# A change to a kernel

A Trainium2 kernel in raw Bass. Each change is traced through the code before it is run; then its result is given, and at the end why.

## The inputs

From the reference program:

~~~python
kernel_name = 'mk_vit_tower_d1_tok_img4096_r4_6351e1'
~~~

The reference program's inputs, by name, type and shape:

~~~text
x: float32 [32, 128, 64, 2]
L0_tok_log_dt: float32 [128]
L0_tok_B: float32 [128, 64, 2]
L0_tok_inv_A_real: float32 [128, 64]
L0_tok_A_imag: float32 [128, 64]
L0_attn_weight: float32 [1024, 1024]
L0_attn_bias: float32 [1024]
L0_ffn_W: float32 [1024, 1024]
L0_ffn_b: float32 [1024]
L0_ffn_A: float32 [4, 8, 1024]
L0_ffn_Bm: float32 [4, 1024, 8]
L0_ffn_Wr: float32 [4, 1024]
~~~

## The kernel

This version passes the check below. Parts that the changes do not touch are left out, as marked.

~~~python
from contextlib import ExitStack
from math import factorial, log, pi
import concourse.bass as bass
from concourse import mybir
F32 = mybir.dt.float32
F32R = mybir.dt.float32r
F16 = mybir.dt.float16
BF16 = mybir.dt.bfloat16
U32 = mybir.dt.uint32
U16 = mybir.dt.uint16
ALU = mybir.AluOpType
ACT = mybir.ActivationFunctionType
AX = mybir.AxisListType
P = 128
C, H, N = 32, 128, 64
L = 1024
E, R = 4, 8
ER = E * R
G = ER + E
KB = L // P
HT = 8
TT = HT * C
# ... lines 23 to 25 left out
KL = 3 * ER + 2
HALF = L // 2
# ... lines 28 to 48 left out
WL = L // KA
# ... lines 50 to 57 left out
FIRST = 2
ACT_FROM = 6
A11, A12, S1, S2, S4, S3, A22 = range(7)
# ... lines 61 to 63 left out
T1, T3, T2, T4 = range(4)
# ... lines 65 to 68 left out
def program(nc, x, log_dt, B, inv_A_real, A_imag, attn_w, attn_b, ffn_w, ffn_b, lora_a, lora_b,
            gate_w, out):
    with ExitStack() as ctx:
        def sb(name, shape, dt=F32):
            return ctx.enter_context(nc.sbuf_tensor(name, shape, dt))
        def sem(name):
            return ctx.enter_context(nc.semaphore(name))
        wa_hi = sb("wa_hi", [P, KB, L], F16)
        wa_lo = sb("wa_lo", [P, KB, L], F16)
        wf_hi = sb("wf_hi", [P, KB, L], F16)
# ... lines 79 to 117 left out
        form_sum = sb("form_sum", [P, HALF])
        form_tok = sb("form_tok", [P, 4, 2, HALF], F16)
        forms = sb("forms", [P, FORMS, HALF])
# ... lines 121 to 141 left out
        x_all = wf_hi[:, :, :].rearrange("p a b -> p (a b)").bitcast(F32)
# ... lines 143 to 147 left out
        last_again = [w[:, :, :].rearrange("p a b -> p (a b)").bitcast(F32)
                      .rearrange("p (a b) -> p a b", b=HALF)[:, 0:KB // 2, HALF // 2:HALF] for w in (wf_hi, wf_lo)]
# ... lines 150 to 163 left out
            return forms[:, f, :].bitcast(F16).rearrange("p (s k t) -> p s k t", s=2, k=KB // 2)[:, part, :, :]
        def form_rows(f):
            return {A11: xn[:, 0:HALF], A12: xn[:, HALF:L], A22: xn_b[:, HALF:L], S1: form_sum[:, :],
                    S2: xn_b[:, 0:HALF], S4: xn[:, HALF:L], S3: form_sum[:, :]}[f]
        def form_slot(f):
            return {A11: 0, A12: 1, A22: 2, S1: 3, S2: 0, S4: 1, S3: 3}[f]
        def again_rows(j):
            return last_again if j == 3 else again
        def again_half(j, a, column):
# ... lines 173 to 178 stand in the diff
            if f == T1:
                return params[:, HALF:L].bitcast(F16)
            return (residual[:, 1, 1, 0:HALF] if f == T4 and j == 3 else forms[:, 3 + f, :]).bitcast(F16)
        def sum_part(j, f, part):
            flat = sum_tok(j, f)[:, part * HALF:(part + 1) * HALF]
            return flat.rearrange("p (a b) -> p a b", b=HALF // 2) if j == 3 else flat
        ps_g1 = ctx.enter_context(nc.psum_tensor("ps_g1", [P, 2, HALF], F32))
        ps_g2 = ctx.enter_context(nc.psum_tensor("ps_g2", [P, 2, HALF], F32))
        ps_a = ctx.enter_context(nc.psum_tensor("ps_a", [P, 2, HALF], F32))
        ps_x = ctx.enter_context(nc.psum_tensor("ps_x", [P, HALF], F32))
        ps_p = ctx.enter_context(nc.psum_tensor("ps_p", [P, HALF], F32))
        def whole(ps):
            return ps[:, :, :].rearrange("p a b -> p (a b)")
        bank_a, bank_b, bank_c = ps_g2[:, 0, :], ps_g2[:, 1, :], ps_x[:, :]
# ... lines 193 to 229 left out
        s_round = sem("whole_turns_ready")
        s_frac = sem("turn_fractions_ready")
        s_decay = sem("decay_ready")
        s_sin = sem("sines_ready")
        s_u = sem("u_ready")
        s_u_hi, s_u_lo = sem("u_hi_ready"), sem("u_lo_ready")
        s_m_hi, s_m_lo = sem("m_hi_ready"), sem("m_lo_ready")
        s_x_all, s_x_squares = sem("all_x_loaded"), sem("x_squares_summed")
        s_m_top, s_m_scale = sem("m_bound_over_partitions"), sem("m_scale_step_done")
# ... lines 239 to 244 stand in the diff
        s_log1, s_log2 = sem("log_var1_ready"), sem("log_var2_ready")
        s_y1, s_y2 = sem("rstd_guess1_ready"), sem("rstd_guess2_ready")
        s_nw1, s_nw2 = sem("newton1_done"), sem("newton2_done")
        s_xn1, s_xn2 = sem("normalised1_ready"), sem("normalised2_ready")
        s_hi1, s_hi2 = sem("x1_hi_ready"), sem("x2_hi_ready")
        s_lo1, s_lo2 = sem("x1_lo_ready"), sem("x2_lo_ready")
        s_x1, s_x2 = sem("x1_transposed"), sem("x2_transposed")
        s_g1 = sem("attn_product_done")
        s_h2 = sem("h2_ready")
# ... lines 254 to 258 left out
        s_g2 = sem("ffn_product_done")
        s_result = sem("result_ready")
        s_out = [sem("result_stored_0"), sem("result_stored_1")]
        s_again, s_sum = sem("ffn_weight_rows_loaded_again"), sem("weight_sums_ready")
# ... lines 263 to 275 left out
        ffn_rows = ffn_w.rearrange("(j p) i -> j p i", p=P)
# ... lines 277 to 283 left out
        def attn_pieces(n):
            ps = (ps_g1, ps_g2, ps_g1, ps_g2, ps_g2, None)[n]
            if ps is None:
# ... lines 287 to 294 left out
        def ffn_columns(n, part):
            return (wf_hi, wf_lo)[part][:, :, (n - KB) * P:(n - KB + 1) * P]
# ... lines 297 to 346 left out
        def quadrant(p, i, o):
            return residual[:, p, i, o * HALF:(o + 1) * HALF]
# ... lines 349 to 354 left out
        def _(sp):
# ... lines 356 to 386 left out
            def turn_x1(t, i):
# ... lines 388 to 392 left out
                else:
                    at_least(sp, s_g1, 2 * t + i)
                sp.wait_ge(s_hi1, 2 * t + i + 1)
                sp.dma_start_transpose(x1_part(0, home), by_token(x1_tok[:, :], 0)).then_inc(s_x1, 16)
                sp.wait_ge(s_lo1, 2 * t + i + 1)
                sp.dma_start_transpose(x1_part(1, home), by_token(x1_tok[:, :], 1)).then_inc(s_x1, 16)
            def turn_lora(t, i):
                at_least(sp, s_g2, 2 * t + i)
# ... lines 401 to 405 left out
            def turn_x2(t, i):
                if (t, i) == (0, 1):
                    sp.wait_ge(s_g1, 2)
                at_least(sp, s_g2, 2 * t + i - 1)
# ... lines 410 to 413 left out
            def store_rows(t, i, p):
                for q in range(HS):
                    sp.dma_start(out_rows[HT * t + HS * i + q, :, :], residual[q * C:(q + 1) * C, p, i, :])\
                        .then_inc(s_out[i], 16)
            def store(t, i):
                sp.wait_ge(s_result, 2 * t + i + 1)
                store_rows(t, i, t % 2)
            def store_pair(t, i, p):
                sp.wait_ge(s_taken, EACH * (t - FIRST) + (5, 8)[i])
# ... lines 423 to 433 stand in the diff
                    sp.wait_ge(s_wf[0], 96)
                    sp.wait_ge(s_wf[1], 128)
                for f in chosen:
                    sp.wait_ge(s_sum_lo, 4 * j + f + 1)
                    sp.dma_start_transpose(
                        combined[:, f, :, :, j * P:(j + 1) * P].rearrange("p s k o -> p (s k) o"),
                        sum_tok(j, f)).then_inc(s_sum_t, 16)
            def turn_form(t, f, lowered, used):
                sp.wait_ge(s_form_lo, LOWERED * (t - FIRST) + lowered)
                if isinstance(t, int) and t == FIRST:
                    sp.wait_ge(s_g2, 2 * FIRST - 1 if f <= A12 else 2 * FIRST)
                    if f > S2:
                        sp.wait_ge(s_sum_t, 192 if f == A22 else 240)
# ... lines 447 to 454 left out
            def turn_second_forms(t):
                turn_form(t, S1, 3, 2)
                turn_form(t, A22, 2, 7)
# ... lines 458 to 460 left out
            def turn_pair_lora(t):
                if isinstance(t, int) and t == FIRST:
                    sp.wait_ge(s_g2, 2 * FIRST)
# ... lines 464 to 471 left out
            def load_weight(first, end):
                for n in range(first, end):
                    rows = attn_rows[n] if n < KB else ffn_rows[n - KB]
# ... lines 475 to 532 left out
            turn_sums(3, (T1, T3, T2))
            turn_second_forms(2)
            turn_third_forms(2)
            turn_sums(3, (T4,))
            def step(t, p, stored=True, loads=True, turns=True, third=True):
                if stored:
                    store_pair(t - 2, 1, p)
                if loads:
                    load_x(t + 2)
                if third:
                    turn_third_forms(t - 1)
                turn_x1(t, 1)
                turn_pair_lora(t - 1)
                turn_form(t - 1, S3, 6, 6)
                turn_first_forms(t)
                if turns:
                    turn_x1(t + 1, 0)
                if loads:
                    turn_x(t + 2)
                store_pair(t - 1, 0, 1 - p)
                turn_second_forms(t)
            step(3, 1, stored=False, third=False)
            for t in range(4, TILES - 2):
                step(t, t % 2)
            step(TILES - 2, 0, loads=False)
            step(TILES - 1, 1, loads=False, turns=False)
# ... lines 559 to 564 left out
            for o in range(2):
                sp.wait_ge(s_taken, EACH * tau + 7 + o)
                for q in range(HS if o == 0 else 2):
                    sp.dma_start(out_rows[HT * t + HS + q, :, o * HALF:(o + 1) * HALF],
                                 residual[q * C:(q + 1) * C, 1, 1, o * HALF:(o + 1) * HALF]).then_inc(s_out[1], 16)
# ... lines 570 to 572 left out
        def _(pe):
            def turn_x(T):
                pe.wait_ge(s_x, 64 * T + 64)
                at_least(pe, s_xt_sb, T)
                for part in range(2):
                    for i in range(SUB):
                        rows = x_raw[:, i, :, :].rearrange("p d (n r) -> p r (d n)", r=2)[:, part, :]
                        mm = pe.transpose(ps_x[:, part * TT + i * P:part * TT + (i + 1) * P], rows,
                                          ident[:, :])
                mm.then_inc(s_xt, 1)
            def s4(T, i):
                whole_words = isinstance(T, int) and 2 * T + i < WHOLE
                if whole_words:
                    pe.wait_ge(s_u, 2 * T + i + 1)
                    pe.wait_ge(s_m, 2 * T + i + 1)
                    products = ((m[:, :, :], turn[:, :, :]),)
                else:
                    pe.wait_ge(s_u_lo, 2 * T + i + 1 - WHOLE)
                    pe.wait_ge(s_m_lo, 2 * T + i + 1 - WHOLE)
                    products = [(m_split[:, i, a, :, :], u_split[:, i, b, :, :]) for a, b in ((0, 0), (0, 1), (1, 0))]
                at_least(pe, s_xn1, 2 * T + i)
                for a in range(KA):
                    for k, (stationary, moving) in enumerate(products):
                        for q in range(HS):
                            mm = pe.matmul(ps_a[q * C:(q + 1) * C, a // 2, (a % 2) * WL:(a % 2 + 1) * WL],
                                           stationary[:, q, a * C:(a + 1) * C], moving[:, q, :],
                                           start=k == 0, stop=k == len(products) - 1)
                mm.then_inc(s_s4, 1)
            def attn_part(t, i, ks, halves=(0, 1), ps=ps_g1):
                for k in ks:
                    for part, ws in ((0, wa_hi), (0, wa_lo), (1, wa_hi)):
                        for o in halves:
                            mm = pe.matmul(ps[:, o, :], x1_part(part, x1_home(t, i))[:, k, :], ws[:, k, o * HALF:(o + 1) * HALF],
                                           start=k == 0 and part == 0 and ws is wa_hi,
                                           stop=k == KB - 1 and part == 1)
                return mm
            def attn(t, i):
                pe.wait_ge(s_x1, 32 * (2 * t + i + 1))
                at_least(pe, s_h2, 2 * t + i)
                attn_part(t, i, range(KB)).then_inc(s_g1, 1)
            def add_squares(rows, ps, first, last):
                upper = rows.bitcast(BF16).rearrange("p (l s) -> p s l", s=2)[:, 1, :]
                for k in range(KB):
                    part = upper[:, k * P:(k + 1) * P]
                    mm = pe.matmul(ps, part, part, start=first and k == 0, stop=last and k == KB - 1)
                return mm
            def square_attn(first, end):
                for n in range(first, end):
                    pe.wait_ge(s_wload[n], 16)
                    mm = add_squares(raw_block(n), ps_g2[:, 0, 0:P], n == 0, n == KB - 1)
                if end == KB:
                    mm.then_inc(s_norm, 1)
# ... lines 625 to 631 left out
            def turn_weight(n):
                for ps, ks in attn_pieces(n):
                    for k in range(ks.start, ks.stop):
                        mm = pe.transpose(ps[:, (k - ks.start) * P:(k - ks.start + 1) * P],
                                          raw_block(n)[:, k * P:(k + 1) * P], ident[:, :])
                mm.then_inc(s_wt, 1)
            def project(t, i):
                pe.wait_ge(s_x2, 32 * (2 * t + i + 1))
                at_least(pe, s_proj_sum, 2 * (2 * t + i))
                x2_hi, x2_lo = x2_part(i, 0), x2_part(i, 1)
                for k in range(KB):
                    pe.matmul(ps_p[:, 0:2 * G], x2_hi[:, k, :], wg[:, k, :, :].rearrange("p a b -> p (a b)"),
                              start=k == 0, stop=False)
                    mm = pe.matmul(ps_p[:, 0:G], x2_lo[:, k, :], wg_hi[:, k, :], start=False, stop=k == KB - 1)
                mm.then_inc(s_proj, 1)
            def ffn_part(t, i, ks, halves=(0, 1)):
                if 0 in ks:
                    at_least(pe, s_result, 2 * t + i)
                x2_hi, x2_lo = x2_part(i, 0), x2_part(i, 1)
# ... lines 651 to 658 stand in the diff
                    mm = pe.matmul(ps_g2[:, o, :], lora_t[0:KL, :], lora_rows(o), start=False, stop=True)
                mm.then_inc(s_g2, 1)
            def turn_lora_a():
                pe.wait_ge(s_wg, 32)
                for k in range(KB):
                    mm = pe.transpose(ps_p[:, k * G:(k + 1) * G], wg_rows[:, k * P:(k + 1) * P], ident[0:G, 0:G])
                mm.then_inc(s_wg_t, 1)
            pe.wait_ge(s_const, 3)
            pe.wait_ge(s_pre_dve, EXPS + 1)
# ... lines 668 to 674 left out
            for first, dst, ready in ((0, ps_g1, PRE - 1), (N, ps_a, PRE)):
                pe.wait_ge(s_pre_dve, ready)
                for a in range(KA):
                    mm = pe.transpose(dst[:, 0, a * P:(a + 1) * P], qn[:, a, first:first + 2 * N], ident[:, :])
                mm.then_inc(s_pre_pe, 1)
# ... lines 680 to 687 left out
            s4(0, 0)
# ... lines 689 to 701 left out
            pe.wait_ge(s_x1, 32)
            attn_part(0, 0, range(0, 4), (0,))
            s4(0, 1)
            attn_part(0, 0, range(4, KB), (0,))
            pe.wait_ge(s_wlo, low_done(5))
            pe.wait_ge(s_wa_dma, 64)
            attn_part(0, 0, range(KB), (1,)).then_inc(s_g1, 1)
            turn_x(1)
            turn_lora_a()
            pe.wait_ge(s_x1, 64)
            attn_part(0, 1, range(0, 6), ps=ps_g2)
            attn_part(0, 1, range(6, KB), ps=ps_g2).then_inc(s_g1, 1)
            pe.wait_ge(s_wg_hi, 1)
            pe.wait_ge(s_wg_lo, 1)
            project(0, 0)
            s4(1, 0)
            pe.wait_ge(s_wf_0, 32)
            pe.wait_ge(s_wf[0], 96)
            pe.wait_ge(s_h2, 2)
            ffn_part(0, 0, range(0, 3), (0,))
            ffn_part(0, 0, range(3, KB), (0,))
            pe.wait_ge(s_wf[1], 128)
            ffn_part(0, 0, range(0, 3), (1,))
            ffn_part(0, 0, range(3, KB), (1,))
# ... lines 726 to 740 stand in the diff
                        mm = pe.matmul(bank, form_part(f, part)[:, k, :], weights(w, k),
                                       start=start and k == 0 and part == 0 and w == 0,
                                       stop=k == KB // 2 - 1 and part == 1, skip_group_check=True)
                return mm
            def add_lora(bank, i, o):
                return pe.matmul(bank, lora_t_pair[0:KL, i, :], lora_rows(o), start=False, stop=True,
                                 skip_group_check=True)
            def plain(row, column):
                def weights(w, k):
                    return (wf_hi, wf_lo)[w][:, KB // 2 * row + k, column * HALF:(column + 1) * HALF]
# ... lines 751 to 755 left out
            def project_pair(t):
                tau = t - FIRST
                for f in (A11, A12, S1, A22):
# ... lines 759 to 764 left out
                for i, first, second in ((0, A11, A12), (1, S1, A22)):
                    at = 2 * G * i
                    for f, rows in ((first, wg[:, 0:KB // 2, :, :]),
                                    (second, wg_diff[:, :, :, :] if i else wg[:, KB // 2:KB, :, :])):
                        for k in range(KB // 2):
# ... lines 770 to 772 left out
                            mm = pe.matmul(ps_p[:, at:at + G], form_part(f, 1)[:, k, :], rows[:, k, 0, :], start=False,
                                           stop=f == second and k == KB // 2 - 1)
                mm.then_inc(s_pair, 1)
# ... lines 776 to 782 left out
            def product_2(t):
                pe.wait_ge(s_form_t[A12], 16 * (t - FIRST) + 16)
                if not isinstance(t, int) or t > FIRST:
                    pe.wait_ge(s_taken, EACH * (t - FIRST) - 1)
                add_form(bank_b, A12, plain(1, 0), True)
            def product_5(t):
# ... lines 789 to 791 left out
                add_form(bank_c, S1, added(T1), True).then_inc(s_product, 1)
            def product_6(t):
# ... lines 794 to 797 left out
                add_form(bank_a, S2, added(T2), False).then_inc(s_product, 1)
# ... lines 799 to 802 left out
            def second_products(t, third=True):
# ... lines 804 to 811 left out
                add_form(bank_a, S3, added(T3), False).then_inc(s_product, 1)
                pe.wait_ge(s_form_t[A22], 16 * tau + 16)
# ... lines 814 to 816 left out
                add_form(bank_b, A22, added(T4), True)
# ... lines 818 to 821 left out
            def pair_step(t):
                s4(t, 1)
                last_lora(t - 2)
                attn(t, 0)
                project_pair(t - 1)
                product_1(t - 1)
                product_2(t - 1)
                product_5(t - 1)
                product_6(t - 1)
                if not isinstance(t, int) or t < TILES - 1:
                    s4(t + 1, 0)
                attn(t, 1)
# ... lines 834 to 854 stand in the diff
            t = TILES - 1
            pair_step(t)
            last_lora(t - 1)
            product_2(t)
            product_1(t)
            project_pair(t)
            product_5(t)
            product_6(t)
            second_products(t)
            last_lora(t)
        @block.scalar
        def _(act):
# ... lines 867 to 899 left out
            def sines(T, i):
                act.wait_ge(s_frac, 2 * T + i + 1)
                act.activation(turn[:, :, :], turn[:, :, :], ACT.Sin, scale=-BELOW_TWO_PI).then_inc(s_sin, 1)
                act.preload_act_table_set("natural_log_exp_and_others")
# ... lines 904 to 924 left out
            def high_1(T, i):
                J = 2 * T + i
                if by_act(T, i):
                    act.wait_ge(s_shift, J + 1 - ACT_FROM)
                    act.wait_ge(s_lo1, J)
# ... lines 930 to 932 left out
                at_least(act, s_x1, 32 * (2 * T + i))
                act.activation(by_token(x1_tok[:, :], 0), y[:, :], ACT.Copy).then_inc(s_hi1, 1)
            def high_2(t, i):
# ... lines 936 to 1002 left out
            sines(0, 0)
# ... lines 1004 to 1013 left out
            sines(0, 1)
# ... lines 1015 to 1031 left out
            high_2(0, 0)
            ffn_hi(15)
            sines(1, 0)
# ... lines 1035 to 1040 left out
            high_2(0, 1)
            decays(1, 1)
            high_1(1, 0)
            sines(1, 1)
# ... lines 1045 to 1052 left out
            def high_sums(j, chosen=(T1, T3, T2, T4)):
                if j == 0:
                    act.wait_ge(s_lbt, 16)
                for f in chosen:
                    act.wait_ge(s_sum, 4 * j + f + 1)
                    at_least(act, s_sum_t, 64 * j)
                    if j == 3 and f == T4:
# ... lines 1060 to 1071 left out
            def high_form(t, f, ready):
                tau = t - FIRST
                if f == A22:
                    act.wait_ge(s_xn2, 2 * t + 2)
                    if isinstance(t, int) and t == FIRST:
                        act.wait_ge(s_sum_lo, 12)
                    else:
                        act.wait_ge(s_form_t[A22], 16 * tau)
                else:
                    act.wait_ge(s_form, 4 * tau + ready)
                    if f == S1:
                        at_least(act, s_form_t[S3], 16 * tau)
                    else:
                        act.wait_ge(s_form_t[{S2: A11, S4: A12, S3: S1}[f]], 16 * tau + 16)
                act.activation(form_tok[:, form_slot(f), 0, :], form_rows(f), ACT.Copy).then_inc(s_form_hi, 1)
            def step(t, i, waves):
                n = after(t, i)
                square_1(*n)
                rstd_guess(*n, stat_1, s_ssq1, s_log1, s_y1, m_eps)
                if waves:
                    high_m(t + 1, i)
                high_1(*n)
                if waves:
                    sines(t + 1, i)
                square_2(t, i, t % 2)
                rstd_guess(t, i, stat_2, s_ssq2, s_log2, s_y2)
                gate_exp(*before(t, i))
                if waves:
                    high_u(t + 1, i)
                high_2(t, i)
# ... lines 1102 to 1104 left out
            def first_half(t, p, waves=True, paired=True, sums=False):
                square_1(t, 1)
                rstd_guess(t, 1, stat_1, s_ssq1, s_log1, s_y1, m_eps)
                if paired:
                    high_form(t - 1, S2, 2)
                    high_form(t - 1, S4, 3)
# ... lines 1111 to 1113 left out
                if waves:
                    sines(t + 1, 0)
# ... lines 1116 to 1124 left out
                if paired:
                    high_form(t - 1, S3, 4)
# ... lines 1127 to 1129 left out
            def second_half(t, p, waves=True, x=True):
                if waves:
# ... lines 1132 to 1135 left out
                    sines(t + 1, 1)
# ... lines 1137 to 1140 left out
                if waves:
                    high_u(t + 1, 1)
                high_form(t, A22, 0)
                high_form(t, S1, 1)
                if waves and x:
                    join_x(t + 2)
                    waves_ahead(t + 2, 0)
            def first_pair():
                square_1(3, 0)
                rstd_guess(3, 0, stat_1, s_ssq1, s_log1, s_y1, m_eps)
# ... lines 1151 to 1162 stand in the diff
                join_x(4)
                phases(4, 0)
                high_sums(3, (T4,))
                square_1(3, 1)
                rstd_guess(3, 1, stat_1, s_ssq1, s_log1, s_y1, m_eps)
                decays(4, 0)
                high_m(4, 0)
                high_1(3, 1)
                sines(4, 0)
# ... lines 1172 to 1176 left out
                high_form(2, S3, 4)
# ... lines 1178 to 1180 left out
            step(1, 0, True)
            high_sums(0)
            waves_ahead(2, 1)
            step(1, 1, True)
# ... lines 1185 to 1205 left out
            high_form(t, S2, 2)
            high_form(t, S4, 3)
            high_form(t, S3, 4)
            pair_exp(t)
            act.wait_ge(s_taken, EACH * (t - FIRST) + 8)
            for q in range(2, HS):
                act.dma_start(out_rows[HT * t + HS + q, :, HALF:L], residual[q * C:(q + 1) * C, 1, 1, HALF:L])\
                    .then_inc(s_out[1], 16)
        @block.gpsimd
        def _(pool):
# ... lines 1216 to 1235 left out
            pool.tensor_tensor(k_re, k_re, ga[:, 0, :], ALU.subtract).then_inc(s_pre_pool, 1)
# ... lines 1237 to 1247 left out
                    one, everywhere = top[:, 2:4], top[:, 4:6]
                pool.partition_all_reduce(everywhere, one, P, bass.bass_isa.ReduceOp.max).then_inc(s_wall, 1)
            pool.wait_ge(s_pre_dve, EXPS + 26)
            pool.wait_ge(s_x_squares, 1)
            pool.partition_all_reduce(m_top[:, 2:4], m_top[:, 0:2], P, bass.bass_isa.ReduceOp.max)\
                .then_inc(s_m_top, 1)
            top_over_partitions(0)
            top_over_partitions(1)
            pool.iota(standard[:, :], pattern=[[1, 1]], base=0, channel_multiplier=0,
# ... lines 1257 to 1268 stand in the diff
                tau = t - FIRST
                pool.wait_ge(s_xn2, 2 * t + 2)
                if not isinstance(t, int) or t > FIRST:
                    pool.wait_ge(s_form_lo, LOWERED * tau)
                pool.tensor_tensor(form_sum[:, :], xn_b[:, 0:HALF], xn_b[:, HALF:L], ALU.add).then_inc(s_form, 1)
            def add_other_forms(t, beside=True):
                tau = t - FIRST
                if beside and not (isinstance(t, int) and t == FIRST):
                    pool.wait_ge(s_s4, 2 * t + 4)
                pool.wait_ge(s_form, 4 * tau + 1)
                pool.tensor_tensor(xn_b[:, 0:HALF], form_sum[:, :], xn[:, 0:HALF], ALU.subtract).then_inc(s_form, 1)
                pool.wait_ge(s_form_lo, LOWERED * tau + 1)
                pool.wait_ge(s_form, 4 * tau + 2)
                pool.tensor_tensor(xn[:, HALF:L], xn[:, HALF:L], xn_b[:, 0:HALF], ALU.subtract).then_inc(s_form, 1)
                if beside:
# ... lines 1284 to 1290 stand in the diff
            with pool.Fori(FIRST + 1, TILES - 1) as t:
                add_first_form(t)
                add_other_forms(t)
            add_first_form(TILES - 1)
            add_other_forms(TILES - 1, beside=False)
        @block.vector
        def _(dve):
            done = [0]
            def link(op, *args, **kwargs):
# ... lines 1300 to 1304 left out
            def round_turns(T, i):
# ... lines 1306 to 1309 left out
                dve.tensor_scalar(turn[:, :, :], phase[:, :, :], MAGIC, MAGIC, ALU.add, ALU.subtract)\
                    .then_inc(s_round, 1)
                dve.wait_ge(s_round, J + 1)
                dve.tensor_tensor(turn[:, :, :], turn[:, :, :], phase[:, :, :], ALU.subtract).then_inc(s_frac, 1)
# ... lines 1314 to 1318 left out
            def low_u(T, i):
                dve.wait_ge(s_u_hi, 2 * T + i + 1 - WHOLE)
                dve.tensor_tensor(u_split[:, i, 1, :, :], turn[:, :, :], u_split[:, i, 0, :, :], ALU.subtract)\
                    .then_inc(s_u_lo, 1)
# ... lines 1323 to 1348 left out
            def make_m(T, i):
                J = 2 * T + i
                dve.wait_ge(s_xt_sb, T + 1)
                if isinstance(T, int):
                    at_least(dve, s_s4, min(J, WHOLE))
                    at_least(dve, s_m, J)
                for part, dst in enumerate((m, m_im)):
                    c = x_t[:, part, i * P:(i + 1) * P].rearrange("p (h c) -> p h c", h=HS)\
                        .unsqueeze(2).broadcast_to((P, HS, KA, C))
                    f = (q1, q2)[part][:, :, columns(T, i)].rearrange("p a h -> p h a")\
                        .unsqueeze(3).broadcast_to((P, HS, KA, C))
                    if isinstance(T, int) and J == 0:
                        dve.wait_ge(s_q, part + 1)
                    dve.tensor_tensor(dst[:, :, :].rearrange("p h (a c) -> p h a c", a=KA), c, f, ALU.mult)\
                        .then_inc(s_terms, 1)
                dve.wait_ge(s_terms, 2 * J + 2)
                dve.tensor_tensor(m[:, :, :], m[:, :, :], m_im[:, :, :], ALU.add).then_inc(s_m, 1)
            def low_m(T, i):
                dve.wait_ge(s_m_hi, 2 * T + i + 1 - WHOLE)
                dve.tensor_tensor(m_split[:, i, 1, :, :], m[:, :, :], m_split[:, i, 0, :, :], ALU.subtract)\
                    .then_inc(s_m_lo, 1)
            def keep_h(T, i):
                J = 2 * T + i
                dve.wait_ge(s_s4, J + 1)
                dve.scalar_tensor_tensor(out=h_tok[:, i, :], in0=whole(ps_a), scalar=m_unscale, in1=bias_bc[:, :],
                                         op0=ALU.mult, op1=ALU.add, accum_out=stat_1[:, 0:1]).then_inc(s_htok, 1)
                dve.wait_ge(s_htok, J + 1)
                dve.tensor_scalar(stat_1[:, 1:2], stat_1[:, 0:1], m_mean, m_bias, ALU.mult, ALU.add)\
                    .then_inc(s_nm1, 1)
# ... lines 1378 to 1388 left out
            def normalise_1(T, i):
# ... lines 1390 to 1395 left out
                at_least(dve, s_lo1, J)
                dve.tensor_scalar(y[:, :], whole(ps_a), stat_1[:, 1:2], stat_1[:, 7:8],
                                  ALU.add, ALU.mult).then_inc(s_xn1, 1)
            def low_1(T, i):
                dve.wait_ge(s_hi1, 2 * T + i + 1)
                at_least(dve, s_x1, 32 * (2 * T + i))
                dve.tensor_tensor(by_token(x1_tok[:, :], 1), y[:, :], by_token(x1_tok[:, :], 0), ALU.subtract)\
                    .then_inc(s_lo1, 1)
            def keep_h2(t, i, p=0, ps=ps_g1):
                j = 2 * t + i
                dve.wait_ge(s_g1, j + 1)
                if isinstance(t, int) and (t, i) == (FIRST + 1, 1):
                    dve.wait_ge(s_sum_t, 256)
                if not isinstance(t, int) or t >= 2:
                    dve.wait_ge(s_out[i], 64 * (t - 1))
                dve.scalar_tensor_tensor(out=residual[:, p, i, :], in0=whole(ps), scalar=unscale[:, 0:1],
                                         in1=h_tok[:, i, :], op0=ALU.mult, op1=ALU.add,
                                         accum_out=stat_2[:, 0:1]).then_inc(s_h2, 1)
                dve.wait_ge(s_h2, j + 1)
                dve.tensor_scalar(stat_2[:, 1:2], stat_2[:, 0:1], -1 / L, None, ALU.mult).then_inc(s_nm2, 1)
            def normalise_2(t, i, p=0):
                j = 2 * t + i
                newton(j, stat_2, s_y2, s_nw2)
                if isinstance(t, int) and t <= FIRST:
                    at_least(dve, s_lo2, min(j, 2 * FIRST))
                else:
                    dve.wait_ge(s_form_lo, LOWERED * (t - FIRST) - 1 + i)
                if isinstance(t, int) and t == FIRST and i:
                    dve.wait_ge(s_sum_lo, 12)
                normal = xn_b if i and not (isinstance(t, int) and t < FIRST) else xn
                dve.tensor_scalar(normal[:, :], residual[:, p, i, :], stat_2[:, 1:2], stat_2[:, 7:8], ALU.add, ALU.mult)\
                    .then_inc(s_xn2, 1)
            def low_2(t, i):
                dve.wait_ge(s_hi2, 2 * t + i + 1)
                at_least(dve, s_x2, 32 * (2 * t + i))
                dve.tensor_tensor(by_token(x2_tok, 1), xn[:, :], by_token(x2_tok, 0), ALU.subtract)\
# ... lines 1432 to 1444 left out
            def gate_end(t, i):
# ... lines 1446 to 1459 left out
                dve.tensor_tensor(lora_split[:, 2 * ER:3 * ER], lora[:, :],
                                  lora_split[:, 0:ER], ALU.subtract).then_inc(s_soft, 1)
            def finish(t, i):
                dve.wait_ge(s_g2, 2 * t + i + 1)
                dve.scalar_tensor_tensor(out=residual[:, t % 2, i, :], in0=whole(ps_g2), scalar=unscale[:, 1:2],
                                         in1=residual[:, t % 2, i, :], op0=ALU.mult, op1=ALU.add).then_inc(s_result, 1)
# ... lines 1466 to 1489 left out
            def attn_lo(*blocks):
                for n in blocks:
                    dve.wait_ge(s_whi, high_done(n))
                    if n >= PE_BLOCKS:
                        dve.scalar_tensor_tensor(out=attn_split(n, 1), in0=raw_block(n), scalar=scale[:, 0:1],
                                                 in1=attn_split(n, 0), op0=ALU.mult, op1=ALU.subtract)\
                            .then_inc(s_wlo, 1)
                        continue
                    for ps, ks in attn_pieces(n):
                        a = dve.scalar_tensor_tensor(out=attn_columns(n, 1, ks),
                                                     in0=ps.rearrange("p (k o) -> p k o", o=P), scalar=scale[:, 0:1],
                                                     in1=attn_columns(n, 0, ks), op0=ALU.mult, op1=ALU.subtract)
                    a.then_inc(s_wlo, 1)
            def ffn_lo(*blocks):
                for n in blocks:
                    dve.wait_ge(s_whi, high_done(n))
                    dve.scalar_tensor_tensor(out=ffn_split(n, 1), in0=raw_block(n), scalar=scale[:, 1:2],
                                             in1=ffn_split(n, 0), op0=ALU.mult, op1=ALU.subtract).then_inc(s_wlo, 1)
            def bound_lora_b():
# ... lines 1509 to 1514 left out
                dve.tensor_scalar(lbb, lbb, bias_stat[:, 1:2], None, ALU.subtract).then_inc(s_lb_top, 1)
# ... lines 1516 to 1535 left out
            def split_lora_b():
# ... lines 1537 to 1544 left out
                dve.tensor_tensor(lbn[:, :, ER:2 * ER], lbm, lbn[:, :, 0:ER], ALU.subtract)
                dve.tensor_tensor(lbn[:, :, KL - 1:KL], lbb.unsqueeze(2), lbn[:, :, KL - 2:KL - 1], ALU.subtract)\
# ... lines 1547 to 1557 left out
            link(dve.tensor_scalar, exp_k, exp_k, MAGIC, None, ALU.subtract)
# ... lines 1559 to 1573 left out
            link(dve.tensor_scalar, zk, zk, MAGIC, None, ALU.subtract)
# ... lines 1575 to 1583 left out
            link(dve.tensor_scalar, ph_k, ph, MAGIC, MAGIC, ALU.add, ALU.subtract)
            tt(ph, ph_k, ph, ALU.subtract)
# ... lines 1586 to 1603 left out
            tt(g[:, 0, :], ga[:, 0, :], gb[:, 1, :], ALU.subtract)
# ... lines 1605 to 1611 left out
            tt(qn[:, :, 0:N], wa[:, 0, :, :], wb[:, 1, :, :], ALU.subtract)
            link(dve.scalar_tensor_tensor, out=qn[:, :, N:2 * N], in0=wa[:, 1, :, :], scalar=-1.0,
                                          in1=wb[:, 0, :, :], op0=ALU.mult, op1=ALU.subtract)
            tt(qn[:, :, 2 * N:3 * N], wb[:, 1, :, :], wa[:, 0, :, :], ALU.subtract)
# ... lines 1616 to 1619 left out
            make_m(0, 0)
# ... lines 1621 to 1623 left out
            weight_norms(0, ps_g2[:, 0, 0:P])
# ... lines 1625 to 1632 left out
            keep_h(0, 0)
# ... lines 1634 to 1639 left out
            dve.wait_ge(s_lo1, 1)
            weight_norms(1, ps_p[:, 0:P])
            make_m(0, 1)
# ... lines 1643 to 1647 left out
            keep_h(0, 1)
# ... lines 1649 to 1656 left out
            keep_h2(0, 0)
            round_turns(1, 0)
            normalise_2(0, 0)
            ffn_lo(14)
            dve.wait_ge(s_wg_hi, 1)
            dve.scalar_tensor_tensor(out=wg_lo, in0=ps_p[:, 0:KB * G].rearrange("p (k o) -> p k o", o=G),
                                     scalar=scale[:, 1:2], in1=wg_hi, op0=ALU.mult, op1=ALU.subtract)\
                .then_inc(s_wg_lo, 1)
            low_2(0, 0)
            ffn_lo(15)
            make_m(1, 0)
            make_u(1, 0)
            dve.wait_ge(s_wf_0, 32)
            keep_h2(0, 1, ps=ps_g2)
            gate_begin(0, 0)
            keep_h(1, 0)
            gate_end(0, 0)
            normalise_2(0, 1)
            normalise_1(1, 0)
            round_turns(1, 1)
            low_1(1, 0)
# ... lines 1678 to 1683 stand in the diff
                    dve.scalar_tensor_tensor(out=sum_part(j, f, 1), in0=sum_rows(j, f), scalar=scale[:, 1:2],
                                             in1=sum_part(j, f, 0), op0=ALU.mult, op1=ALU.subtract)\
                        .then_inc(s_sum_lo, 1)
            def difference_of_lora_a():
                low, high = wg[:, 0:KB // 2, :, :], wg[:, KB // 2:KB, :, :]
                dve.wait_ge(s_lbt, 16)
                dve.wait_ge(s_wg_lo, 1)
                dve.tensor_tensor(wg_gap, high[:, :, 0, :], low[:, :, 0, :], ALU.subtract).then_inc(s_wg_gap, 1)
                dve.wait_ge(s_wg_gap, 1)
                dve.tensor_tensor(wg_gap, wg_gap, high[:, :, 1, :], ALU.add).then_inc(s_wg_gap, 1)
                dve.wait_ge(s_wg_gap, 2)
                dve.tensor_tensor(wg_gap, wg_gap, low[:, :, 1, :], ALU.subtract).then_inc(s_wg_gap, 1)
# ... lines 1696 to 1698 left out
                dve.tensor_tensor(wg_diff[:, :, 1, :], wg_gap, wg_diff[:, :, 0, :], ALU.subtract)\
                    .then_inc(s_wg_gap, 1)
            def low_first(t):
                dve.wait_ge(s_form_hi, LOWERED * (t - FIRST) + 1)
                dve.tensor_tensor(form_tok[:, 0:2, 1, :], xn[:, :].rearrange("p (a l) -> p a l", a=2),
                                  form_tok[:, 0:2, 0, :], ALU.subtract).then_inc(s_form_lo, 1)
            def low_form(t, f, ready):
                dve.wait_ge(s_form_hi, LOWERED * (t - FIRST) + ready)
                dve.tensor_tensor(form_tok[:, form_slot(f), 1, :], form_rows(f), form_tok[:, form_slot(f), 0, :],
                                  ALU.subtract).then_inc(s_form_lo, 1)
# ... lines 1709 to 1742 left out
            def pair_gate_end(t):
# ... lines 1744 to 1761 left out
                dve.tensor_tensor(lora_split_pair[:, :, 2 * ER:3 * ER], lora_pair[:, :, :],
                                  lora_split_pair[:, :, 0:ER], ALU.subtract).then_inc(s_pair_soft, 1)
            def step(t, i):
                n, b = after(t, i), before(t, i)
                finish(t - 1, i)
                keep_h(*n)
                make_m(t + 1, i)
                normalise_1(*n)
                round_turns(t + 1, i)
                low_1(*n)
                low_m(t + 1, i)
                keep_h2(t, i, t % 2)
                make_u(t + 1, i)
                gate_begin(*b)
                normalise_2(t, i, t % 2)
                gate_end(*b)
                low_u(t + 1, i)
                low_2(t, i)
            def next_h(T, i, t, k, following):
                keep_h(T, i)
                if following:
                    make_m(t + 1, k)
# ... lines 1784 to 1789 left out
            def pair_step(t, p, following=True):
                keep_h(t, 1)
                end_22(t - 2, p)
                if following:
                    make_m(t + 1, 0)
# ... lines 1795 to 1797 left out
                low_form(t - 1, S2, 4)
                low_form(t - 1, S4, 5)
# ... lines 1800 to 1802 left out
                keep_h2(t, 0, p)
# ... lines 1804 to 1806 left out
                normalise_2(t, 0, p)
                take_p1(t - 1, 1 - p)
                pair_gate_end(t - 1)
                if following:
                    low_u(t + 1, 0)
                low_form(t - 1, S3, 6)
# ... lines 1813 to 1817 left out
                keep_h2(t, 1, p)
# ... lines 1819 to 1821 left out
                normalise_2(t, 1, p)
                end_12(t - 1, 1 - p)
                take_p7(t - 1, 1 - p)
                if following:
                    low_u(t + 1, 1)
                low_form(t, A22, 2)
                low_form(t, S1, 3)
                end_21(t - 1, 1 - p)
            step(1, 0)
            low_sums(0)
            difference_of_lora_a()
            step(1, 1)
            low_sums(1)
            finish(1, 0)
            next_h(2, 1, 2, 0, True)
            keep_h2(2, 0, 0)
            make_u(3, 0)
            gate_begin(1, 1)
            normalise_2(2, 0, 0)
            gate_end(1, 1)
# ... lines 1842 to 1868 stand in the diff
            take_p5(2, 0)
            keep_h2(3, 0, 1)
            make_u(4, 0)
            pair_gate_begin(2)
            normalise_2(3, 0, 1)
            pair_gate_end(2)
            low_u(4, 0)
            take_p6(2, 0)
            low_form(2, S3, 6)
            low_first(3)
            next_h(4, 0, 3, 1, True)
            keep_h2(3, 1, 1)
            make_u(4, 1)
            end_11(2, 0)
            normalise_2(3, 1, 1)
            end_12(2, 0)
            take_p7(2, 0)
            low_u(4, 1)
            low_form(3, A22, 2)
            low_form(3, S1, 3)
# ... lines 1889 to 1896 left out
            low_form(t, S2, 4)
            low_form(t, S4, 5)
            low_form(t, S3, 6)
# ... lines 1900 to 1925 left out
~~~

## The check

Each version is built for the chip and then run in the instruction-level simulator with its race detector on. The run must end, and the outputs must be finite and agree with the reference within bounds. A version can fail by a data race, a semaphore race, a deadlock, NaN or inf, wrong values, a read of memory that it has not written, or a refusal by the build. The simulator fills memory that was never written with NaN and refuses most reads of bytes that still belong to an earlier tile.

## Change 1, to the kernel above

~~~diff
--- before.py
+++ after.py
@@ -173,6 +173,10 @@
             if j == 3:
                 return last_again[a][:, 2 * column:2 * column + 2, :]
             return again[a][:, column * HALF:(column + 1) * HALF]
+        def weight_sums(j):
+            (low, low_2), (high, high_2) = ([again_half(j, a, column) for column in range(2)] for a in range(2))
+            return ((T1, low, high, low), (T3, high, high_2, high), (T2, high_2, high_2, low),
+                    (T4, low_2, low_2, high_2))
         def sum_rows(j, f):
             return {T1: again_half(j, 0, 0), T3: again_half(j, 1, 0), T2: again_half(j, 1, 1), T4: again_half(j, 0, 1)}[f]
         def sum_tok(j, f):
@@ -239,6 +243,8 @@
         s_terms = sem("m_terms_ready")
         s_m = sem("m_ready")
         s_s4 = sem("s4_product_done")
+        s_g2_right = sem("last_plain_product_right_half_done")
+        s_again_last = sem("last_ffn_weight_rows_loaded_again")
         s_htok = sem("h_by_token_ready")
         s_nm1, s_nm2 = sem("minus_mean1_ready"), sem("minus_mean2_ready")
         s_ssq1, s_ssq2 = sem("square_sum1_ready"), sem("square_sum2_ready")
@@ -423,11 +429,11 @@
                 store_rows(t, i, p)
             def load_again(j):
                 if j == 3:
-                    sp.wait_ge(s_g2, 2 * FIRST)
+                    sp.wait_ge(s_g2_right, 1)
                 else:
                     at_least(sp, s_sum_lo, 4 * j)
                 for half in range(2):
-                    sp.dma_start(again_rows(j)[half], ffn_rows[j + KB // 2 * half]).then_inc(s_again, 16)
+                    sp.dma_start(again_rows(j)[half], ffn_rows[j + KB // 2 * half]).then_inc(s_again_last if j == 3 else s_again, 16)
             def turn_sums(j, chosen=(T1, T3, T2, T4)):
                 if j == 0:
                     sp.wait_ge(s_wf_0, 32)
@@ -651,8 +657,9 @@
                 for k in ks:
                     for xs, ws in ((x2_hi, wf_hi), (x2_hi, wf_lo), (x2_lo, wf_hi)):
                         for o in halves:
-                            pe.matmul(ps_g2[:, o, :], xs[:, k, :], ws[:, k, o * HALF:(o + 1) * HALF],
-                                      start=k == 0 and xs is x2_hi and ws is wf_hi, stop=False)
+                            mm = pe.matmul(ps_g2[:, o, :], xs[:, k, :], ws[:, k, o * HALF:(o + 1) * HALF],
+                                           start=k == 0 and xs is x2_hi and ws is wf_hi, stop=False)
+                return mm
             def ffn_end(t, i):
                 pe.wait_ge(s_lora_t, 16 * (2 * t + i + 1))
                 for o in range(2):
@@ -726,15 +733,19 @@
             pe.wait_ge(s_lbt, 16)
             ffn_end(0, 0)
             turn_x(2)
-            def step(t, i, ahead=False):
+            def step(t, i):
                 b = before(t, i)
                 s4(*after(t, i))
                 attn(t, i)
                 project(*b)
                 ffn_part(*b, range(KB))
-                if ahead:
-                    s4(t + 1, i)
                 ffn_end(*b)
+            def attn_around_s4(t, T):
+                pe.wait_ge(s_x1, 32 * (2 * t + 1 + 1))
+                pe.wait_ge(s_h2, 2 * t + 1)
+                attn_part(t, 1, range(0, KB // 2))
+                s4(T, 0)
+                attn_part(t, 1, range(KB // 2, KB)).then_inc(s_g1, 1)
             def add_form(bank, f, weights, start):
                 for k in range(KB // 2):
                     for part, w in ((0, 0), (0, 1), (1, 0)):
@@ -834,21 +845,22 @@
                 second_products(t - 1)
             step(1, 0)
             step(1, 1)
-            step(2, 0, ahead=True)
-            attn(2, 1)
+            s4(2, 1)
+            attn(2, 0)
+            project(1, 1)
+            ffn_part(1, 1, range(KB), (1,)).then_inc(s_g2_right, 1)
+            attn_around_s4(2, 3)
+            ffn_part(1, 1, range(KB), (0,))
+            ffn_end(1, 1)
             attn(3, 0)
             s4(3, 1)
             product_1(2)
+            product_2(2)
             project_pair(2)
-            product_2(2)
             product_5(2)
             product_6(2)
             product_3(2)
-            pe.wait_ge(s_x1, 32 * (2 * 3 + 1 + 1))
-            pe.wait_ge(s_h2, 2 * 3 + 1)
-            attn_part(3, 1, range(0, KB // 2))
-            s4(4, 0)
-            attn_part(3, 1, range(KB // 2, KB)).then_inc(s_g1, 1)
+            attn_around_s4(3, 4)
             second_products(2, third=False)
             with pe.Fori(4, TILES - 1) as t:
                 pair_step(t)
@@ -1151,12 +1163,12 @@
                 high_1(3, 0)
                 high_m(3, 1)
                 split_x(4)
-                sines(3, 1)
                 square_2(2, 1, 0)
                 rstd_guess(2, 1, stat_2, s_ssq2, s_log2, s_y2)
+                sines(3, 1)
+                high_form(2, A22, 0)
                 high_sums(3, (T1, T3, T2))
                 high_u(3, 1)
-                high_form(2, A22, 0)
                 high_form(2, S1, 1)
                 high_form(2, S2, 2)
                 high_form(2, S4, 3)
@@ -1257,12 +1269,7 @@
                       allow_small_or_imprecise_dtypes=True)
             def sum_weights(j):
                 pool.wait_ge(s_again, 32 * j + 32)
-                if j == 3:
-                    pool.wait_ge(s_lo1, 2 * FIRST + 3)
-                low, high = again_half(j, 0, 0), again_half(j, 1, 0)
-                low_2, high_2 = again_half(j, 0, 1), again_half(j, 1, 1)
-                for f, out_, less, of in ((T1, low, high, low), (T3, high, high_2, high), (T2, high_2, high_2, low),
-                                          (T4, low_2, low_2, high_2)):
+                for f, out_, less, of in weight_sums(j):
                     at_least(pool, s_sum, 4 * j + f)
                     pool.tensor_tensor(out_, less, of, ALU.subtract).then_inc(s_sum, 1)
             def add_first_form(t):
@@ -1284,7 +1291,7 @@
                     pool.wait_ge(s_g1, 2 * t + 3)
                 pool.wait_ge(s_form_lo, LOWERED * tau + 3)
                 pool.tensor_tensor(form_sum[:, :], xn_b[:, HALF:L], xn_b[:, 0:HALF], ALU.subtract).then_inc(s_form, 1)
-            for j in range(4):
+            for j in range(3):
                 sum_weights(j)
             add_first_form(FIRST)
             add_other_forms(FIRST)
@@ -1678,6 +1685,11 @@
             make_m(1, 1)
             make_u(1, 1)
             low_2(0, 1)
+            def sum_weights(j):
+                dve.wait_ge(s_again_last, 32)
+                for f, out_, less, of in weight_sums(j):
+                    dve.wait_ge(s_sum, 4 * j + f)
+                    dve.tensor_tensor(out_, less, of, ALU.subtract).then_inc(s_sum, 1)
             def low_sums(j, chosen=(T1, T3, T2, T4)):
                 for f in chosen:
                     dve.wait_ge(s_sum_hi, 4 * j + f + 1)
@@ -1842,27 +1854,29 @@
             low_u(3, 0)
             low_first(2)
             keep_h(3, 0)
-            finish(1, 1)
+            low_sums(2, (T1, T3))
             normalise_1(3, 0)
             make_m(3, 1)
             low_1(3, 0)
+            keep_h2(2, 1, 0)
             round_turns(3, 1)
             low_m(3, 1)
-            low_sums(2)
-            keep_h2(2, 1, 0)
+            low_sums(2, (T2, T4))
+            normalise_2(2, 1, 0)
+            finish(1, 1)
+            sum_weights(3)
             make_u(3, 1)
-            normalise_2(2, 1, 0)
+            low_form(2, A22, 2)
+            low_u(3, 1)
             low_sums(3, (T1, T3, T2))
-            low_u(3, 1)
-            low_form(2, A22, 2)
             low_form(2, S1, 3)
+            keep_h(3, 1)
             low_form(2, S2, 4)
             low_form(2, S4, 5)
             low_sums(3, (T4,))
-            keep_h(3, 1)
-            make_m(4, 0)
             normalise_1(3, 1)
             take_p1(2, 0)
+            make_m(4, 0)
             round_turns(4, 0)
             low_1(3, 1)
             low_m(4, 0)
~~~

### Trace

1. Hunks in order.
- `weight_sums(j)` lists the four in-place subtractions.
- New semaphores `s_g2_right` and `s_again_last`.
- `load_again(3)` waits `s_g2_right` instead of `s_g2 >= 4`, and increments `s_again_last`.
- `ffn_part` returns its last matmul.
- PE `step` loses `ahead`. `attn_around_s4` is added.
- PE tile 2: the plain product (1,1) is split into its right half, attn(2,1) around s4(3,0), then its left half. `product_2(2)` moves before `project_pair(2)`.
- ACT: `square_2(2,1)` and its rstd go before `sines(3,1)`. A22 goes before `high_sums(3)`.
- Pool makes sums 0..2 only and loses the `s_lo1` wait.
- DVE gets its own `sum_weights(3)` and a new order around `finish(1,1)`, `keep_h2(2,1)`, `keep_h(3,1)` and `take_p1`.

2. Does the early reload overwrite weights still in use? `last_again` views each wf tensor as fp32 [P, 8, 512] and takes `[:, 0:4, 256:512]`. In fp16 that is k = 0..3, columns 512..1023. `ffn_part(1, 1, range(KB), (1,))` reads all k, columns 512..1023. `.then_inc(s_g2_right, 1)` sits on its last matmul, and matmuls complete in program order by the Trainium skill's TensorE page. The later left half reads columns 0..511 only. `product_2` reads `plain(1, 0)`: k = 4..7, columns 0..511. These are disjoint from the reload. The bodies of some later products are left out, but the reload already preceded them.

3. Is the split accumulation sound? The right half starts at `ps_g2[:, 1, :]` with k == 0 and the left at `ps_g2[:, 0, :]`. They are different banks, so by the skill's PSUM page one start flag does not clear the other's bits. In between, attn writes `ps_g1` and s4 writes `ps_a`. `ffn_end` adds lora to both halves with start=False. Both halves wait `s_result >= 3`, which `finish(1, 0)` gives before this point in DVE order. That closes the product.

4. Does attn(2,1) find `ps_g1` free? It waits `s_x1 >= 192` and `s_h2 >= 5`, and keep_h2(2,0) gives 5. s4(3,0) waits `s_xn1 >= 6`, which normalise_1(2,1) gives. Its u and m halves come before `keep_h(3, 0)` on DVE. attn(3,0) then needs `s_h2 >= 6`, from `keep_h2(2, 1, 0)`.

5. Sum counts. Pool brings `s_sum` to 12. DVE waits `s_again_last >= 32`, the full count of both DMAs. It then waits 12, 13, 14, 15 before T1(0), T3(1), T2(2), T4(3), and ends at 16. The unpacking gives low=(0,0), low_2=(0,1), high=(1,0), high_2=(1,1), as before. Each in-place step waits for the preceding one, so the same-engine read-after-write has its semaphore. Pool's last increment is awaited before DVE's first, so no two increments compete for a value. Pool's j = 0..2 needs `s_again` 32, 64, 96, and only those loads feed it.

6. Operands: DVE takes [P,2,256] fp32 views, all in SBUF and starting at partition 0. They are legal, with no quadrant difference.

7. Does Pool's lost `s_lo1 >= 7` wait protect anything it still does? `add_first_form(2)` waits `s_xn2 >= 6`, and normalise_2(2,1) waits `s_sum_lo >= 12`. Overwriting `xn[:, HALF:L]` waits `s_form_lo >= 1`. The last write of `form_sum` waits `s_form_lo >= 3`, which is still S1's number: low_first 1, A22 2, S1 3.

8. Cycle search, DVE against PE.
- `keep_h(3,0)` needs s4(3,0). PE reaches it after attn(2,0), project(1,1), the right half and half of attn(2,1). None of these needs a later DVE step.
- `keep_h2(2,1)` needs `s_g1 >= 6`, whose increment now precedes the left half.
- `finish(1,1)` needs `s_g2 >= 4`, so `s_lora_t >= 64`. `gate_end(1,1)` is already issued.
- If SP placed `store(1,1)` ahead of x1(2,1), a cycle would arise. That SP order is left out, so it cannot be used as a fault.

9. ACT against DVE.
- ACT: high_1(3,0), high_m(3,1), square_2(2,1), rstd, sines(3,1), A22, sums 3 (T1,T3,T2), high_u(3,1), S1.
- DVE: make_m(3,1), low_1(3,0), keep_h2(2,1), round_turns(3,1), low_m(3,1), low_sums(2,(T2,T4)), normalise_2(2,1), finish, sum_weights(3), make_u, low A22, low_u, low sums 3, S1.
- square_2 waits for keep_h2, which needs nothing later on ACT. sines waits `s_frac`, given by round_turns. A22 waits `s_xn2 >= 6` and `s_sum_lo >= 12`, both after the rstd and before DVE's sum_weights. high_sums waits `s_sum` 13..15. high_u comes next and frees low_u. No cycle appears. The hi/lo counts keep their orders A22, S1, S2, S4 and T1, T3, T2.

10. Does a product write `ps_g2` while `finish(1,1)` reads it? Formerly finish preceded low_1(3,0), so attn(3,0) implied it. Now it comes after low_1(3,0), and the printed `product_2` has no wait on `s_result`. However, PE runs `s4(3, 1)` before `product_1(2)`. s4(3,1) waits for u(3,1), and DVE produces that in make_u and low_u, after `finish(1, 1)` in its FIFO. That order closes both banks, whatever product_1's hidden lines wait on.

11. Does `keep_h2(2,1)` before low_sums(2,(T2,T4)) damage the `again` rows? It writes `residual[:, 0, 1, :]`. The place of `again` is left out, but the waits on `s_sum_lo >= 12` guard `xn_b` and ACT's `form_tok` slots 2 and 3, two 4 KiB areas matching the two rows. No printed line points to the residual.

12. x2 of (1,1) is now read later, by the left half. `turn_form` for forms above A12 waits `s_g2 >= 4`, and A11/A12 wait 3, as for the other x2 half. `turn_pair_lora(2)` waits 4. For x1, the visible branch waits on `s_g1`.

13. `keep_h(3,1)` before S2/S4: it needs s4(3,1), so attn(3,0), x1(3,0) and u/m(3,1), whose DVE parts all come earlier. h_tok row 1 was consumed by keep_h2(2,1), and stat_1 by ACT's high_1(3,0), whose `s_xn1` s4(3,1) waits for. The printed tail of SP puts only turn_sums(3) and the second and third forms last, so x1(3,0) is not behind S2. `take_p1(2)` before make_m(4,0) needs product_1(2), which does not need m(4,0).

14. Weighing: no fault was traced. The riskiest access is product_2's write to `ps_g2[:, 1, :]` against finish(1,1), closed by s4(3,1)'s wait on u. Residual risk lies in the hidden SP order and the hidden aliases. The forecast is a pass.

Verdict before the run: it passes the check (chance of passing: 80 in 100).

### Result

The version passed the check. It also gave the right result on a Trainium2 chip.

## Why change 1 passed

A near version failed with a semaphore race:

~~~text
SemaphoreRace: SP (I-265) increments semaphore 201:ffn_weight_rows_loaded_again from 96 to 112 and is not ordered after Pool (I-4387)'s wait for it >= 96, which can be met by SP (I-239) (incremented it to 80), SP (I-240) (incremented it to 96) and also by SP (I-240) (incremented it to 96) and this update: on hardware the wait may pass after either.
~~~

From that version to this one:

~~~diff
--- before.py
+++ after.py
@@ -245,4 +245,5 @@
         s_s4 = sem("s4_product_done")
         s_g2_right = sem("last_plain_product_right_half_done")
+        s_again_last = sem("last_ffn_weight_rows_loaded_again")
         s_htok = sem("h_by_token_ready")
         s_nm1, s_nm2 = sem("minus_mean1_ready"), sem("minus_mean2_ready")
@@ -433,5 +434,5 @@
                     at_least(sp, s_sum_lo, 4 * j)
                 for half in range(2):
-                    sp.dma_start(again_rows(j)[half], ffn_rows[j + KB // 2 * half]).then_inc(s_again, 16)
+                    sp.dma_start(again_rows(j)[half], ffn_rows[j + KB // 2 * half]).then_inc(s_again_last if j == 3 else s_again, 16)
             def turn_sums(j, chosen=(T1, T3, T2, T4)):
                 if j == 0:
@@ -1686,5 +1687,5 @@
             low_2(0, 1)
             def sum_weights(j):
-                dve.wait_ge(s_again, 32 * j + 32)
+                dve.wait_ge(s_again_last, 32)
                 for f, out_, less, of in weight_sums(j):
                     dve.wait_ge(s_sum, 4 * j + f)
~~~

The easiest thing to break was the count that Pool waits on. `load_again(3)` now waits only for `sp.wait_ge(s_g2_right, 1)`, a PE increment that no printed line orders after Pool's `pool.wait_ge(s_again, 32 * j + 32)` at j = 2, which is 96.

The near version kept all eight reload DMAs on `s_again`. Its message shows this fault: SP's I-265 raises the semaphore from 96 to 112, unordered after Pool's I-4387, the wait for >= 96, which can be met by I-239 (to 80) and I-240 (to 96), and also by I-240 together with this update.

The rule comes from the message. The Trainium skill's DMA page gives the chip's reason: a later DMA's early engine increments can fill an earlier DMA's count, so Pool could subtract rows that have not all landed.

Here `.then_inc(s_again_last if j == 3 else s_again, 16)` leaves six DMAs on `s_again`, ending at 96. `dve.wait_ge(s_again_last, 32)` needs both last DMAs in full. Loads 1 and 2 stay gated by `at_least(sp, s_sum_lo, 4 * j)`, behind the previous sums.

The kernel before the change shared one semaphore behind `sp.wait_ge(s_g2, 2 * FIRST)`, which is 4. That this ordered the late load after Pool's wait, or after the increments which that wait counted, follows from its passing. The chain likely runs through left-out lines.

The trace in hindsight. The forecast was right. Step 5 closed the main risk: `s_again` reaches 32, 64, 96 and "only those loads feed it", while DVE awaits the full 32 of the other semaphore. It did not say what the early load would have done on a shared semaphore. Recounted: `s_sum` 12 to 16, `s_x1` 192, `s_h2` 5 and 6, `s_lora_t` 64, reload columns 512..1023 for k = 0..3.

Steps 2, 8, 11, 12 and 13 rest partly on left-out lines: later product bodies, SP's order, the place of `again`, the rest of `turn_x1`. The passing run settles the doubts about deadlock and overlapping memory for the check, and the chip run gave the right result; neither shows those lines.

To carry over. When one DMA of a series is released earlier by a new semaphore, check that its completion increment is ordered, for every wait on the count it shares that does not itself count this increment, after that wait or after the increments that the wait counted. If it is not, its own semaphore, with the consumer awaiting that one's full count, is one cure, as here.
